# A change to a kernel

A Trainium2 kernel in raw Bass. Each change is traced through the code before it is run; then its result is given, and at the end why.

## The inputs

From the reference program:

~~~python
kernel_name = 'mk_adaln_d2_jaxref_r4_989a66'
~~~

The reference program's inputs, by name, type and shape:

~~~text
L0_attn_x: float32 [8, 1024, 256]
L0_attn_W_qkv: float32 [256, 768]
L0_attn_W_out: float32 [256, 256]
L0_ffn_w_gate: float32 [704, 256]
L0_ffn_w_up: float32 [704, 256]
L0_ffn_w_down: float32 [256, 704]
L0_c: float32 [8, 256]
L0_wmod: float32 [256, 1536]
L1_attn_W_in: float32 [1024, 256]
L1_attn_conv_w: float32 [512, 1, 4]
L1_attn_conv_b: float32 [512]
L1_attn_W_x: float32 [96, 512]
L1_attn_W_dt: float32 [512, 64]
L1_attn_b_dt: float32 [512]
L1_attn_log_A: float32 [512, 16]
L1_attn_D_param: float32 [512]
L1_attn_W_out: float32 [256, 512]
L1_attn_ln_w: float32 [256]
L1_attn_ln_b: float32 [256]
L1_ffn_base_W: float32 [256, 256]
L1_ffn_base_b: float32 [256]
L1_ffn_shared_A: float32 [16, 256]
L1_ffn_shared_B: float32 [256, 16]
L1_ffn_routed_A: float32 [6, 16, 256]
L1_ffn_routed_B: float32 [6, 256, 16]
L1_ffn_router_W: float32 [6, 256]
L1_ffn_router_b: float32 [6]
L1_c: float32 [8, 256]
L1_wmod: float32 [256, 1536]
~~~

## The kernel

This version passes the check below. Parts that the changes do not touch are left out, as marked.

~~~python
import math
from contextlib import ExitStack
import numpy as np
import concourse.bass as bass
from concourse import mybir
F32 = mybir.dt.float32
BF16 = mybir.dt.bfloat16
I32 = mybir.dt.int32
ALU = mybir.AluOpType
ACT = mybir.ActivationFunctionType
AX = mybir.AxisListType
P = 128
T, D = 1024, 256
KD = D // P
QT = T // P
NH, HD = 16, 16
CH = 512
CT = CH // P
HG = 4
NG = NH // HG
VW = 32
NPART = 3
NPROD = 6
NROW = NPROD * HD
KROWS = NROW + 2 * NPART
MASKED = -1.0e30
EPS = 1e-5
SA, CA, GA, SB, CB, GB = range(6)
Q_PARTS = (0, 0, 1, 0, 2, 1)
K_PARTS = (0, 1, 0, 2, 0, 1)
class At:
    def __init__(self, base, unroll, k):
        self.base, self.unroll, self.k = base, unroll, k
    def back(self, n):
        return At(self.base, self.unroll, self.k - n)
    def times(self, n, c=0):
        if isinstance(self.base, int):
            return n * (self.base * self.unroll + self.k) + c
        assert n * self.k + c >= 0
        return self.base * (n * self.unroll) + (n * self.k + c)
    def over(self, n, m=1, c=0):
        assert self.unroll % n == 0
        v = m * (self.k // n) + c
        if isinstance(self.base, int):
            return self.base * (m * self.unroll // n) + v
        assert v >= 0
        return self.base * (m * self.unroll // n) + v
def wait(eng, sem, value):
    if not isinstance(value, int) or value > 0:
        eng.wait_ge(sem, value)
def wait_before(eng, sem, value, passed):
    wait(eng, sem, value)
    if not isinstance(value, int):
        eng.sem_inc(passed, 1)
# ... lines 55 to 58 left out
def pipeline(eng, step, total, unroll, first, lag):
# ... lines 60 to 62 left out
    if loops > 0:
        with eng.Fori(0, loops) as base:
            for k in range(first, first + unroll):
                step(At(base, unroll, k), True, first)
    for s in range(first + loops * unroll, total + lag):
        step(At(s // unroll, unroll, s % unroll), s < total, s)
def setup(nc, A, S, K):
    sems = []
    with ExitStack() as local:
        def sb(name, shape, dt=F32):
            return local.enter_context(nc.sbuf_tensor(name, shape, dt))
        def sem(name):
            sems.append(nc.alloc_semaphore(name=name))
            return sems[-1]
        B = A["L0_c"].shape[0]
        psT = [local.enter_context(nc.psum_tensor(f"psT{i}", [P, 512], F32)) for i in range(4)]
        psM = local.enter_context(nc.psum_tensor("psM", [B, 3, 512], F32))
        ct = sb("ct", [P, 2, KD, B])
        sct = sb("sct", [P, 2, KD, B])
        wmod = sb("wmod", [P, 2, KD, 6 * D])
        mod = sb("mod_sb", [B, 2, 6, D])
        sgn = sb("sgn", [B, 2, 2, D])
        c_in, w_in, silu_done, mm_done, mod_raw, mod_sgn, mod_abs, mod_done, mod_st = (
            sem(n) for n in ("c_in", "wmod_in", "silu_c", "mod_mm", "mod_raw", "mod_sgn", "mod_abs", "mod_done", "mod_st"))
        id_set, id_done, tr_done, ev_done = sem("id_set"), sem("id_done"), sem("col_tr"), sem("col_ev")
        alp = K["alp"]
        al, alr, one = sb("al", [P, P]), sb("alr", [P, 2, P]), sb("one", [P, 1])
        al_in, al_step, one_set, ones = sem("al_in"), sem("al_step"), sem("one_set"), sem("ones")
        block = local.enter_context(nc.Block())
        @block.sync
        def _(sp):
            with nc.allow_non_contiguous_dma(reason="a few thousand elements, once"):
                for l in range(2):
                    for k in range(KD):
                        sp.dma_start(ct[:, l, k, :], A[f"L{l}_c"][:, k * P:(k + 1) * P].rearrange("b p -> p b")).then_inc(c_in, 16)
            sp.dma_start(al[:, :], A["alibi"]).then_inc(al_in, 16)
            for l in range(2):
                sp.dma_start(wmod[:, l, :, :], A[f"L{l}_wmod"].rearrange("(k p) n -> p k n", p=P)).then_inc(w_in, 16)
            sp.wait_ge(mod_done, 4)
            sp.dma_start(S["mod"], mod[:, :, :, :]).then_inc(mod_st, 16)
            sp.wait_ge(ones, 2)
            sp.wait_ge(al_step, 5)
            sp.wait_ge(mod_st, 16)
        @block.gpsimd
        def _(pool):
# ... lines 108 to 123 stand in the diff
            act.activation(sct[:, :, :, :], ct[:, :, :, :], ACT.Silu).then_inc(silu_done, 1)
            act.wait_ge(one_set, 1)
            for rows in (K["QS"], K["KS"]):
                rows = rows[NROW:KROWS, :, :, :].rearrange("p g h t -> p (g h t)")
                act.activation(rows, one[NROW:KROWS, :].to_broadcast(rows.shape), ACT.Copy).then_inc(ones, 1)
        @block.tensor
        def _(pe):
            pe.wait_ge(silu_done, 1)
            pe.wait_ge(w_in, 32)
            pe.wait_ge(id_done, 1)
            for l in range(2):
                wait(pe, mod_raw, l)
                for n in range(3):
                    for k in range(KD):
                        last = pe.matmul(psM[:, n, :], sct[:, l, k, :], wmod[:, l, k, n * 512:(n + 1) * 512],
                                         start=(k == 0), stop=(k == KD - 1))
                last.then_inc(mm_done, 1)
            pe.wait_ge(mod_done, 4)
            j = 0
            for (l, v) in ((0, SA), (0, CA), (1, SB), (1, CB)):
                for k in range(KD):
                    if j >= 4:
                        pe.wait_ge(ev_done, j - 3)
                    pe.transpose(psT[j % 4][:, 0:B], mod[:, l, v, k * P:(k + 1) * P], K["ident"][0:B, 0:B]).then_inc(tr_done, 1)
                    j += 1
        @block.vector
        def _(dve):
            dve.memset(one[:, :], 1.0).then_inc(one_set, 1)
            dve.wait_ge(al_in, 16)
            dve.tensor_copy(alp[:, 0, :], al[:, :]).then_inc(al_step, 1)
            dve.wait_ge(al_step, 1)
            dve.tensor_tensor(alr[:, 0, :], al[:, :], alp[:, 0, :], ALU.subtract).then_inc(al_step, 1)
            dve.wait_ge(al_step, 2)
            dve.tensor_copy(alp[:, 1, :], alr[:, 0, :]).then_inc(al_step, 1)
            dve.wait_ge(al_step, 3)
            dve.tensor_tensor(alr[:, 1, :], alr[:, 0, :], alp[:, 1, :], ALU.subtract).then_inc(al_step, 1)
            dve.wait_ge(al_step, 4)
            dve.tensor_copy(alp[:, 2, :], alr[:, 1, :]).then_inc(al_step, 1)
            for l in range(2):
# ... lines 163 to 167 left out
                dve.tensor_scalar(sgn[:, l, :, :], gates, 0.0, 2.0, ALU.is_ge, ALU.mult).then_inc(mod_sgn, 1)
# ... lines 169 to 182 left out
def load_unit(sp, S, K, g, b):
    for j in range(NPROD):
        for dst, parts, off in ((K["QS"], Q_PARTS, 0), (K["KS"], K_PARTS, D)):
            src = S["parts"][parts[j], off + g * HG * HD:off + (g + 1) * HG * HD, bass.ds(b * T, T)]
            sp.dma_start(dst[j * HD:(j + 1) * HD, g, :, :], src.rearrange("(h c) t -> c h t", c=HD)).then_inc(S["unit_in"][g], 16)
    sp.dma_start(K["V"][:, g, :, :], S["v"][bass.ds(b * T, T), g * HG * VW:(g + 1) * HG * VW].rearrange("(t p) c -> p t c", p=P)).then_inc(S["unit_in"][g], 16)
def project_qkv(nc, A, S, K):
    sems = []
    with ExitStack() as local:
        def sb(name, shape, dt=F32):
            return local.enter_context(nc.sbuf_tensor(name, shape, dt))
        def ps(name, shape, dt=F32):
            return local.enter_context(nc.psum_tensor(name, shape, dt))
        def sem(name):
            sems.append(nc.alloc_semaphore(name="a_" + name))
            return sems[-1]
        B = A["L0_attn_x"].shape[0]
        total = B * T // CH
# ... lines 201 to 211 left out
        part = sb("a_part", [P, 2, NPART, 4, CH], BF16)
# ... lines 213 to 222 left out
        passed = sem("passed")
        stored, half_set, ones_set = [sem("stored0"), sem("stored1")], sem("half"), sem("ones")
# ... lines 225 to 230 left out
        def _(sp):
# ... lines 232 to 236 left out
            def step(f, g, c):
# ... lines 238 to 241 left out
                if f is not None and isinstance(f.base, int) and f.base == 0 and f.k == 1:
                    for g_ in range(NG):
                        for p in range(NPART):
                            sp.dma_start(K["KS"][NROW + p:NROW + p + 1, g_, :, :], K["alp"][g_ * HG * QT:(g_ + 1) * HG * QT, p, :]).then_inc(S["alp_put"], 16)
# ... lines 246 to 249 left out
                if c is not None:
                    sl = c.k % 2
                    tokens = bass.ds(c.times(CH), CH)
                    wait_before(sp, lo_done, c.times(4, 4), passed)
# ... lines 254 to 263 left out
        def _(dve):
# ... lines 265 to 269 left out
            def step(f, g, c):
# ... lines 271 to 279 left out
                if f is not None:
# ... lines 281 to 286 left out
                    wait_before(dve, rs_done, f.times(1, -1), passed)
# ... lines 288 to 322 left out
        def _(act):
            act.wait_ge(ones_set, 4)
            def coarse(c, m):
                wait(act, qk_done, c.times(4, m + 1))
                act.activation(part[:, c.k % 2, 0, m, :], qk[:, m, :], ACT.Copy, scale=HD ** -0.5 if m < 2 else 1.0).then_inc(hi_done, 1)
            def middle(c, m):
                wait(act, rest_done, c.times(4, m + 1))
                act.activation(part[:, c.k % 2, 1, m, :], rest[:, m, :], ACT.Copy).then_inc(mid_done, 1)
            def step(f, g, c):
# ... lines 332 to 347 left out
                if c is not None:
# ... lines 349 to 352 left out
                    act.activation(v[:, c.k % 2, :, :, 0:HD], vp[:, :, :].rearrange("p t (h c) -> p t h c", c=HD), ACT.Copy).then_inc(v_done, 1)
# ... lines 354 to 383 left out
def bank_pieces(last):
    pieces = []
    for i in range(QT):
        W = (QT - i) * P
        parts = [(0, CH), (1, W - CH)] if W > CH else [(0, W)]
        for c, w in parts:
            n = HG // 2 if last and i == QT - 1 else CH // w
            pieces += [(i, c, range(h, h + n), w) for h in range(0, HG, n)]
    return pieces
def attend(nc, A, S, K):
    sems = []
    with ExitStack() as local:
        def sb(name, shape, dt=F32):
            return local.enter_context(nc.sbuf_tensor(name, shape, dt))
        def ps(name, shape, dt=F32):
            return local.enter_context(nc.psum_tensor(name, shape, dt))
        def sem(name):
            sems.append(nc.alloc_semaphore(name="b_" + name))
            return sems[-1]
        B = A["L0_attn_x"].shape[0]
        NQ = HG * QT
        total = B * NG
        R0 = NROW
        NDMA = 2 * NPROD + 1
        RING = 3
        QS, KS, V = K["QS"], K["KS"], K["V"]
        Pr = sb("b_P", [P, 2, HG, T])
        Ps = sb("b_Ps", [P, 2, HG, 2 * P])
        SMALL = QT - 2
        G = sb("b_G", [P, 2, NQ])
        Gc = sb("b_Gc", [P, 2, 2, NQ])
        MAXES, EXPS = bank_pieces(True), bank_pieces(False)
        NM, NE_ = len(MAXES), len(EXPS)
        assert NM % RING == 0 and NE_ + 1 == NM
        G_AT = 4
        gT = sb("b_gT", [NQ, 2, P])
        gp = sb("b_gp", [NQ, 2, NPART, P], BF16)
        gr = sb("b_gr", [NQ, 2, P])
        OT = sb("b_OT", [P, T])
        O = sb("b_O", [P, QT, D])
        rden = sb("b_rden", [P, QT, HG])
        pS = ps("b_pS", [P, RING, CH])
        pT = ps("b_pT", [P, RING, CH])
        pO = ps("b_pO", [P, T])
        s_in = S["unit_in"]
        alp_put = S["alp_put"]
        sems += s_in + [alp_put]
# ... lines 431 to 437 stand in the diff
            def at(n):
                return At(n // NG, NG, n % NG) if n < total else None
            step(at(0), None)
            step(at(1), None)
            step(at(2), at(0))
            with eng.Fori(0, B - 1) as base:
                for k in range(1, NG + 1):
                    step(At(base, NG, k + 2), At(base, NG, k))
            for u in range((B - 1) * NG + 1, total):
                step(at(u + 2), at(u))
        def is_first(u):
            return isinstance(u.base, int) and u.base == 0 and u.k == 0
        def joined_before(m, u):
            if m is not None:
                return None if is_first(m) else m.back(1)
            n = u.base * NG + u.k + 1
            return At(n // NG, NG, n % NG) if n < total else None
# ... lines 455 to 460 stand in the diff
        @block.sync
        def _(sp):
            for half in range(2):
                sp.sem_inc(o_st[half], 16)
            def load(m):
                wait(sp, pv_done, m.times(QT, -QT * (NG - 1)))
                load_unit(sp, S, K, m.k % NG, m.over(NG))
            def put_maxima(m):
                g, sl = m.k % NG, m.k % 2
                wait(sp, g_parts, m.times(1, 1))
                for p in range(NPART):
                    sp.dma_start(QS[R0 + NPART + p:R0 + NPART + p + 1, g, :, :], gp[:, sl, p, :]).then_inc(g_put[g], 16)
            def store(u):
                if u.k % 2:
                    half, b = u.k % NG // 2, u.over(NG)
                    wait(sp, o_done, u.times(1, 1))
                    sp.dma_start(S["o"][bass.ds(b * T, T), half * P:(half + 1) * P].rearrange("(t p) c -> p t c", p=P),
                                 O[:, :, half * P:(half + 1) * P]).then_inc(o_st[half], 16)
            def step(m, u):
                if m is not None and (not isinstance(m.base, int) or m.base * NG + m.k + 1 < total):
                    load(At(m.base, NG, m.k + 1))
                joined = joined_before(m, u)
                if joined is not None:
                    put_maxima(joined)
# ... lines 485 to 492 left out
        def _(pool):
            def split(m):
                g, sl = m.k % NG, m.k % 2
                if not (isinstance(m.base, int) and m.base * NG + m.k < 2):
                    wait(pool, g_put[(m.k - 2) % NG], m.back(2).over(NG, 16 * NPART, 16 * NPART))
                wait_before(pool, g_ev, m.times(1, 1), passed)
                pool.tensor_copy(gp[:, sl, 0, :], gT[:, sl, :]).then_inc(g_step, 1)
                wait(pool, g_step, m.times(3, 1))
                pool.tensor_tensor(gr[:, sl, :], gT[:, sl, :], gp[:, sl, 0, :], ALU.subtract).then_inc(g_step, 1)
                wait_before(pool, g_step, m.times(3, 2), passed)
# ... lines 503 to 512 stand in the diff
            pe.wait_ge(alp_put, 16 * NPART * NG)
            def scores(u, j):
                g, (i, c, heads, w) = u.k % NG, EXPS[j]
                kt = QT - 1 - i
                place = j if j < G_AT else j + 1
                wait(pe, p_done, u.times(NE_, sum((r if r < G_AT else r + 1) <= place - RING for r in range(NE_)) if place >= RING else j - RING + 1))
                if place == G_AT % RING:
                    wait(pe, g_ev, u.times(1, 1))
                if place == G_AT + RING:
                    after = 2 if not isinstance(u.base, int) or u.base * NG + u.k + 1 < total else 1
# ... lines 523 to 532 stand in the diff
                wait(pe, s_max, m.times(NM, j - RING + 1))
                first = qt * P + c * CH
                for n, h in enumerate(heads):
                    p = pS[:, j % RING, n * w:(n + 1) * w]
                    last = pe.matmul(p, QS[0:R0 + NPART, g, h, qt * P:(qt + 1) * P], KS[0:R0 + NPART, g, h, first:first + w], start=True, stop=(c > 0))
                    if c == 0:
                        last = pe.matmul(p[:, 0:P], K["ident_bf"][:, :], K["mask_qk"][:, :], start=False, stop=True)
                last.then_inc(s_mm, 1)
# ... lines 541 to 547 stand in the diff
                for h in range(HG):
                    last = pe.matmul(pO[h * VW:(h + 1) * VW, c * CH:c * CH + w], V[:, g, kt, h * VW:(h + 1) * VW],
                                     weights(i, h, c, w), start=(i == 0), stop=(i == QT - 1), skip_group_check=True)
                if (c + 1) * CH >= (kt + 1) * P:
                    last.then_inc(pv_done, 1)
            def turn_maxima(m, u):
                wait(pe, g_joined, m.times(1, 1))
                if u is not None:
                    wait(pe, p_done, u.times(NE_, G_AT - RING + 1))
                pe.transpose(pT[0:NQ, G_AT % RING, 0:P], G[:, m.k % 2, :], K["ident"][:, :]).then_inc(g_tr, 1)
            def turn(u):
                wait(pe, oT_out, u.times(1, 1))
                for t in range(QT):
                    last = pe.transpose(pO[:, t * P:(t + 1) * P], OT[:, t * P:(t + 1) * P], K["ident"][:, :])
# ... lines 562 to 564 left out
            def step(m, u):
                turned, joined = turned_before(u), joined_before(m, u)
                if m is not None:
                    wait(pe, s_in[m.k % NG], m.over(NG, 16 * NDMA, 16 * NDMA))
                if u is not None:
                    wait(pe, g_put[u.k % NG], u.over(NG, 16 * NPART, 16 * NPART))
                for j in range(NM):
                    if j == G_AT and joined is not None:
                        turn_maxima(joined, u)
                    if u is not None and j < NE_:
# ... lines 575 to 588 left out
        def _(act):
            def lift(u):
                wait(act, pv_done, u.times(QT, QT))
                wait(act, o_tr, u.times(1, 0))
                act.activation(OT[:, :], pO[:, :], ACT.Copy).then_inc(oT_out, 1)
            def lift_maxima(m):
                wait(act, g_tr, m.times(1, 1))
                wait(act, g_parts, m.times(1, -1))
                act.activation(gT[:, m.k % 2, :], pT[0:NQ, G_AT % RING, 0:P], ACT.Copy).then_inc(g_ev, 1)
            def step(m, u):
                turned, joined = turned_before(u), joined_before(m, u)
                for j in range(NE_):
                    if j == G_AT:
                        if turned is not None:
                            lift(turned)
                        if joined is not None:
                            lift_maxima(joined)
                    if u is not None:
                        i, c, heads, w = EXPS[j]
                        place = j if j < G_AT else j + 1
                        wait(act, t_mm, u.times(NE_, j + 1))
                        t = Ps[:, i - SMALL, :, :] if i >= SMALL else Pr[:, i % 2, :, :]
                        act.activation(t[:, heads[0]:heads[-1] + 1, c * CH:c * CH + w],
                                       pT[:, place % RING, 0:len(heads) * w].rearrange("p (h w) -> p h w", w=w), ACT.Exp).then_inc(p_done, 1)
# ... lines 613 to 615 left out
        def _(dve):
            dve.memset(Gc[:, :, :, :], -MASKED).then_inc(gc_set, 1)
            dve.wait_ge(gc_set, 1)
            def normalise(u):
# ... lines 620 to 626 left out
                dve.tensor_tensor(O[:, :, g * HG * HD:(g + 1) * HG * HD].rearrange("p t (h c) -> p t h c", h=HG), o[:, :, :, 0:HD],
                                  rden[:, :, :].unsqueeze(3).to_broadcast([P, QT, HG, HD]), ALU.mult).then_inc(o_done, 1)
# ... lines 629 to 647 left out
KF = -(-FF // P)
FR = FF - (KF - 1) * P
# ... lines 650 to 656 left out
def prepare(nc, A, S, K):
    sems = []
    with ExitStack() as local:
        def sb(name, shape, dt=F32):
            return local.enter_context(nc.sbuf_tensor("w_" + name, shape, dt))
        def sem(name):
            sems.append(nc.alloc_semaphore(name="w_" + name))
            return sems[-1]
        gate, up, down = sb("gate", [P, KF, D]), sb("up", [P, KF, D]), sb("down", [P, KD, FF])
        w_in, w_x, w_dt = sb("win", [P, 8, D]), sb("wx", [96, 512]), sb("wdt", [P, 4, 64])
        w_out, base, acat = sb("wout", [P, KD, 512]), sb("base", [P, KD, D]), sb("acat", [118, D])
# ... lines 668 to 695 left out
        for n, w in enumerate((gate, up)):
            for r in range(KF):
                rows = P if r < KF - 1 else FR
# ... lines 699 to 706 left out
        def _(sp):
# ... lines 708 to 719 left out
            sp.dma_start(base[:, :, :], A["L1_ffn_base_W"].rearrange("(r p) k -> p r k", p=P)).then_inc(turn_in, 16)
# ... lines 721 to 729 left out
        def _(pe):
            pe.wait_ge(turn_in, 16 * (14 + KD * NQB))
            for j, (src, dst) in enumerate(turns):
# ... lines 733 to 736 left out
                rows, cols = src.shape
                pe.transpose(psT[j % 8][0:cols, 0:rows], src, K["ident"][0:rows, 0:rows]).then_inc(tr, 1)
        @block.scalar
        def _(act):
            for j, (src, dst) in enumerate(turns):
                rows, cols = src.shape
# ... lines 743 to 746 left out
                act.activation(dst, turned, ACT.Copy).then_inc(ev, 1)
# ... lines 748 to 778 left out
def feed_forward(nc, A, S, K):
    sems = []
    with ExitStack() as local:
        def sb(name, shape, dt=F32):
            return local.enter_context(nc.sbuf_tensor("c_" + name, shape, dt))
        def ps(name, shape):
            return local.enter_context(nc.psum_tensor("c_" + name, shape, F32))
        def sem(name):
            sems.append(nc.alloc_semaphore(name="c_" + name))
            return sems[-1]
# ... lines 789 to 791 left out
        XS, OS = 16, 4
# ... lines 793 to 814 left out
        stored, passed = [sem(f"stored{i}") for i in range(XS)], sem("passed")
# ... lines 816 to 824 left out
        def _(sp):
            sp.dma_start(w_o[:, :, :], A["L0_attn_W_out"].rearrange("(k p) n -> p k n", p=P)).then_inc(w_in, 16)
            def load(n):
                if n.k % QT == 0:
                    wait(sp, h_done, n.times(1, -QT))
                    sp.dma_start(mrow[:, n.k // QT % 2, :, :].rearrange("p v d -> p (v d)"),
                                 S["mod"][bass.ds(n.over(QT), 1), 0, GA:GB, :].rearrange("b v d -> b (v d)").to_broadcast([P, 3 * D])).then_inc(m_in[n.k // QT % 2], 16)
# ... lines 832 to 835 left out
            def step(a, e, n_, d, b, h_, q, c, o_):
                if a is not None:
# ... lines 838 to 843 left out
                    if a.k % QT == 2:
                        m = a.back(2)
                        wait(sp, x2_d, m.times(1, -QT))
                        sp.dma_start(gbrow[:, m.k // QT % 2, :], S["mod"][bass.ds(m.over(QT), 1), 0, GB, :].to_broadcast([P, D])).then_inc(gb_in[m.k // QT % 2], 16)
# ... lines 848 to 901 left out
        def _(act):
            act.wait_ge(half_s, 4)
            def step(a, e, n_, d, b, h_, q, c, o_):
# ... lines 905 to 910 left out
                if a is not None:
                    wait(act, o_tr, a.times(1, 1))
                    wait(act, wo_mm, a.times(1, -1))
                    act.activation(oT[:, a.k % 2, :, :], p_tr[:, 0, :, :], ACT.Copy).then_inc(oT_done, 1)
                if b is not None:
                    wait(act, gu_mm, b.times(1, -1))
                    act.activation(xqT[:, b.k % 2, :, :], p_tr[:, 1, :, :], ACT.Copy).then_inc(xqT_d, 1)
# ... lines 918 to 921 left out
                if c is not None:
# ... lines 923 to 926 left out
                    act.activation(hqT[0:FR, c.k % 2, 5, :], p_hT[0:FR, 1, P:2 * P], ACT.Copy).then_inc(hqT_d, 1)
# ... lines 928 to 975 left out
        def _(dve):
            def step(a, e, n_, d, b, h_, q, c, o_):
# ... lines 978 to 1022 left out
                if o_ is not None:
                    wait(dve, gb_in[o_.k // QT % 2], o_.over(2 * QT, 16, 16))
                    wait(dve, dn_mm, o_.times(1, 1))
                    wait(dve, x2_d, o_.times(1, -1))
                    dve.tensor_tensor(out_g[:, so, :], p_dn[:, :], gbrow[:, o_.k // QT % 2, :], ALU.mult).then_inc(og_d, 1)
# ... lines 1028 to 1030 left out
                if a is not None:
                    wait(dve, m_in[a.k // QT % 2], a.over(2 * QT, 16, 16))
# ... lines 1033 to 1035 left out
                if e is not None:
                    wait(dve, st_done, e.times(1, 1))
                    wait_before(dve, rs_done, e.times(1, -1), passed)
# ... lines 1039 to 1046 left out
DN, NS, DR, TAPS = 512, 16, 64, 4
# ... lines 1048 to 1058 left out
HS, BG = 4, 4
def state_space(nc, A, S, K):
    sems = []
    with ExitStack() as local:
        def sb(name, shape, dt=F32):
            return local.enter_context(nc.sbuf_tensor("d_" + name, shape, dt))
        def ps(name, shape):
            return local.enter_context(nc.psum_tensor("d_" + name, shape, F32))
        def sem(name):
            sems.append(nc.alloc_semaphore(name="d_" + name))
            return sems[-1]
# ... lines 1070 to 1092 left out
        stat, rs_step, rs, xn1, h_mul, h1_d, xn2, h1_st, passed = (
            sem(n) for n in ("stat", "rs_step", "rs", "xn1", "h_mul", "h1", "xn2", "h1_st", "passed"))
# ... lines 1095 to 1120 left out
        def _(sp):
# ... lines 1122 to 1133 left out
            def spread_b(at, g):
                rows = S["bs"][g * BG:(g + 1) * BG, tokens(at)]
                sp.dma_start(Bn[:, g % 2, :, :], rows.rearrange("(o n) t -> o n t", o=1).to_broadcast([P, BG, CH])).then_inc(b_in[g % 2], 16)
            def load(f):
                if f.k % 2 == 0:
                    wait_before(sp, h1_d, f.times(1, -2), passed)
                    sp.dma_start(mrow[:, f.k // 2 % 2, SA:CA + 1, :].rearrange("p v d -> p (v d)"),
                                 S["mod"][bass.ds(f.over(2), 1), 1, SA:CA + 1, :].rearrange("b v d -> b (v d)").to_broadcast([P, 2 * D])).then_inc(m_in[f.k // 2 % 2], 16)
                wait_before(sp, front_mm, f.times(NF, TR + KD - NF), passed)
                sp.dma_start(x[:, :, :], tiles(S["x2"][tokens(f), :])).then_inc(x_in, 16)
            def step(at, is_front, s):
# ... lines 1145 to 1147 left out
                if c is not None:
                    wait_before(sp, dBu_d, c.times(2 * NS, 2 * BG), passed)
                    spread_b(c, 2)
                if f is not None:
                    wait_before(sp, h1_d, f.times(1, 1), passed)
# ... lines 1153 to 1156 left out
                if q is not None:
                    wait_before(sp, act_read, q.times(NF, WX + 1), passed)
                    sp.dma_start(S["bs"][:, tokens(q)], xb[DR:DR + NS, :]).then_inc(b_st, 16)
                    wait_before(sp, b_st, q.times(16, 16), passed)
                    if c is not None:
                        wait_before(sp, dBu_d, c.times(2 * NS, 6 * BG), passed)
                    spread_b(q, 0)
                if q is not None:
                    if c is not None:
                        wait_before(sp, dBu_d, c.times(2 * NS, 8 * BG), passed)
                    spread_b(q, 1)
                if e is not None:
                    wait_before(sp, x3_d, e.times(1, 1), passed)
                    sp.dma_start(tiles(S["x3"][tokens(e), :]), x2e[:, :, :]).then_inc(stored, 16)
                if c is not None:
                    wait_before(sp, stored, c.times(16), passed)
                    wait_before(sp, h1_st, c.times(16, 16), passed)
                    sp.dma_start(h1e[:, :, :], tiles(S["r"][tokens(c), :])).then_inc(e_in, 16)
                    sp.dma_start(x2e[:, :, :], tiles(S["x2"][tokens(c), :])).then_inc(e_in, 16)
                if f is not None and f.k % 2 == 0:
                    wait_before(sp, x3_d, f.times(1, -2), passed)
                    sp.dma_start(mrow[:, f.k // 2 % 2, GA, :], S["mod"][bass.ds(f.over(2), 1), 1, GA, :].to_broadcast([P, D])).then_inc(g_in[f.k // 2 % 2], 16)
# ... lines 1179 to 1181 left out
        def _(pe):
            pe.wait_ge(set_up, 1)
            def spread_c(c, n):
# ... lines 1185 to 1189 left out
                else:
                    wait(pe, hC_dve, c.times(len(DVE_C), sum(i < n for i in DVE_C)))
                pe.matmul(pC[:, :], pick[:, NS + n:NS + n + 1].to_broadcast([96, P]), bc[:, c.k % 2, :], start=True, stop=True).then_inc(c_mm, 1)
            def spread(c, e, n):
# ... lines 1194 to 1197 left out
                if n == 2 and c is not None:
                    wait(pe, silu_u, c.times(1, 1))
                    wait_before(pe, yz_d, c.times(1, 0), passed)
# ... lines 1201 to 1206 left out
            def sum_state(c, n):
                if n in POOL_C:
                    wait_before(pe, hC_pool, c.times(len(POOL_C), POOL_C.index(n) + 1), passed)
                else:
                    wait_before(pe, hC_dve, c.times(len(DVE_C), DVE_C.index(n) + 1), passed)
# ... lines 1212 to 1280 left out
        def _(act):
# ... lines 1282 to 1289 left out
            def keep_last(c, n):
                wait(act, scanned, c.times(NS * MD, MD * n + MD))
                act.activation(last_h[:, n, :, :], h[:, n % HS, :, CH - 1:CH], ACT.Copy).then_inc(last_put, 1)
            def evacuate_c(c, n):
# ... lines 1294 to 1296 left out
                act.activation(Cn[:, j % 2, :], pC[:, :], ACT.Copy).then_inc(c_ev, 1)
# ... lines 1298 to 1329 left out
            def inner(q, m):
# ... lines 1331 to 1333 left out
                act.activation(xi[:, m, TAPS - 1:], p, ACT.Copy).then_inc(act_read, 1)
# ... lines 1335 to 1349 left out
            def gate(q, m):
# ... lines 1351 to 1353 left out
                act.activation(z[:, q.k % 2, m, :], p, ACT.Copy).then_inc(act_read, 1)
            def take_x(q):
                wait(act, lo_d, q.times(1, 0))
                wait(act, b_st, q.times(16, 0))
                act.activation(xb[:, :], bank(q, WX)[0:96, :], ACT.Copy).then_inc(act_read, 1)
            def split_hi(q):
                wait(act, act_read, q.times(NF, WX + 1))
                wait(act, c_mm, q.times(NS, -NS))
                act.activation(bc[DR:96, q.k % 2, :], xb[DR:96, :], ACT.Copy).then_inc(hi_d, 1)
            def split_mid(q):
                wait(act, rest_d, q.times(1, 1))
                act.activation(mid[DR:96, :], rest[DR:96, :], ACT.Copy).then_inc(mid_d, 1)
                wait(act, mid_d, q.times(1, 1))
                act.activation(bc[32:DR, q.k % 2, :], mid[DR:96, :], ACT.Copy).then_inc(mid_put, 1)
# ... lines 1368 to 1395 left out
        def _(pool):
            pool.wait_ge(set_up, 1)
            def weigh(c, n):
# ... lines 1399 to 1403 left out
                pool.tensor_tensor(h[:, n % HS, :, :], h[:, n % HS, :, :], Cn[:, j % 2, :].unsqueeze(1).to_broadcast([P, MD, CH]), ALU.mult).then_inc(hC_pool, 1)
            def unit(c, e, n):
# ... lines 1406 to 1412 left out
                for j in range(2):
                    wait(pool, scanned, c.times(NS * MD, MD * (n - 2) + 2 * j + 2))
                    pool.tensor_tensor(dBu[:, n % 2, 2 * j:2 * j + 2, :], dtu[:, c.k % 2, 2 * j:2 * j + 2, :],
                                       Bn[:, n // BG % 2, n % BG, :].unsqueeze(1).to_broadcast([P, 2, CH]), ALU.mult).then_inc(dBu_d, 1)
# ... lines 1417 to 1445 left out
        def _(dve):
            for t, value in ((half, -0.5), (eps, EPS), (minus, -1.0), (growth, GROWTH), (v_max, V_MAX)):
                dve.memset(t[:, :], value).then_inc(const, 1)
            for i in range(3):
                dve.tensor_copy(pick[32 * i:32 * i + 32, :], K["ident_bf"][0:32, 0:32]).then_inc(const, 1)
            for i in range(NQB):
                dve.tensor_copy(eye[i * QB:(i + 1) * QB, :], K["ident"][0:QB, 0:QB]).then_inc(const, 1)
# ... lines 1453 to 1455 left out
            for m in range(MD):
                dve.tensor_scalar(diag[:, m, :], eye[:, :], Dp[:, m, :], None, ALU.mult).then_inc(const, 1)
                for j in range(TAPS):
                    dve.tensor_scalar(cdiag[:, m, j, :], K["ident"][:, :], conv_w[:, m, j:j + 1], None, ALU.mult).then_inc(const, 1)
# ... lines 1460 to 1475 left out
            def weigh(c, n):
# ... lines 1477 to 1480 left out
                dve.tensor_tensor(h[:, n % HS, :, :], h[:, n % HS, :, :], pC[:, :].unsqueeze(1).to_broadcast([P, MD, CH]), ALU.mult).then_inc(hC_dve, 1)
# ... lines 1482 to 1486 left out
            def stats(f, j):
# ... lines 1488 to 1497 left out
                wait_before(dve, rs, f.times(2, j - 1), passed)
# ... lines 1499 to 1511 left out
            def split_rest(q):
                rows = slice(DR, 96)
# ... lines 1514 to 1516 left out
                dve.tensor_tensor(rest[rows, :], xb[rows, :], bc[rows, q.k % 2, :], ALU.subtract).then_inc(rest_d, 1)
            def split_lo(q):
                rows = slice(DR, 96)
                wait(dve, mid_d, q.times(1, 1))
                wait(dve, rest_d, q.times(1, 1))
                dve.tensor_tensor(bc[0:32, q.k % 2, :], rest[rows, :], mid[rows, :], ALU.subtract).then_inc(lo_d, 1)
# ... lines 1523 to 1539 left out
def experts(nc, A, S, K):
    sems = []
    with ExitStack() as local:
        def sb(name, shape, dt=F32):
            return local.enter_context(nc.sbuf_tensor("e_" + name, shape, dt))
        def ps(name, shape):
            return local.enter_context(nc.psum_tensor("e_" + name, shape, F32))
        def sem(name):
            sems.append(nc.alloc_semaphore(name="e_" + name))
            return sems[-1]
        B = A["L0_attn_x"].shape[0]
        total = B * T // CH
        XS, HS_, GS = 8, 4, 4
# ... lines 1553 to 1575 left out
        def _(sp):
            sp.dma_start(rb[:, :], A["L1_ffn_router_b"].rearrange("(o e) -> o e", o=1).to_broadcast([P, NE])).then_inc(rb_in, 16)
            def load(n):
                wait(sp, stored[n % XS], n // XS * 16)
                sp.dma_start(x[:, n % XS, :, :], S["x3"][n * CH:(n + 1) * CH, :].rearrange("(t p) d -> p t d", p=P)).then_inc(x_in[n % XS], 16)
                if n % 2 == 0:
                    wait(sp, og_d, n - 2 * (GS - 1))
                    sp.dma_start(gate[:, n // 2 % GS, :], S["mod"][n // 2:n // 2 + 1, 1, GB, :].to_broadcast([P, D])).then_inc(g_in[n // 2 % GS], 16)
# ... lines 1584 to 1628 left out
        def _(act):
            def step(f, g_, d, c):
# ... lines 1631 to 1633 left out
                if c is not None:
                    wait(act, hw_tr, c + 1)
                    wait(act, o_mm, c - 1)
                    act.activation(hwT[:, c % 2, :], p_hw[0:NHW, :], ACT.Copy).then_inc(hwT_d, 1)
# ... lines 1638 to 1664 left out
        def _(dve):
# ... lines 1666 to 1674 left out
            def step(f, g_, d, c):
# ... lines 1676 to 1686 left out
                if d is not None:
                    wait(dve, a_mm, d + 1)
                    wait(dve, ex_d, d)
                    dve.tensor_tensor(lg[:, :, :], p_a[:, d % 2, :, NA:NA + NE], rb[:, :].unsqueeze(1).to_broadcast([P, CT, NE]), ALU.add).then_inc(soft, 1)
# ... lines 1691 to 1728 left out
                if d is not None:
# ... lines 1730 to 1744 left out
                    dve.tensor_tensor(hw[:, d % 2, :, RK:NA].rearrange("p t (e r) -> p t e r", r=RK), p_a[:, d % 2, :, RK:NA].rearrange("p t (e r) -> p t e r", r=RK),
                                      w[:, :, :].unsqueeze(3).to_broadcast([P, CT, NE, RK]), ALU.mult).then_inc(hw_d, 1)
                if c is not None:
# ... lines 1748 to 1750 left out
                    dve.tensor_tensor(og[:, c % 2, :, :], p_o[:, :, :], gate[:, c // 2 % GS, :].unsqueeze(1).to_broadcast([P, CT, D]), ALU.mult).then_inc(og_d, 1)
# ... lines 1752 to 1757 left out
def build(nc, A, out):
    B = A["L0_attn_x"].shape[0]
    S = {"out": out.rearrange("b t d -> (b t) d")}
    for name, shape, dt in (("mod", [B, 2, 6, D], F32), ("parts", [NPART, 2 * D, B * T], BF16), ("v", [B * T, NH * VW], F32),
                            ("o", [B * T, D], F32), ("x2", [B * T, D], F32), ("x3", [B * T, D], F32), ("r", [B * T, D], F32), ("bs", [NS, B * T], F32)):
        S[name] = nc.dram_tensor("scratch_" + name, shape, dt, kind="Internal").ap()
# ... lines 1764 to 1770 stand in the diff
            S["unit_in"] = [nc.alloc_semaphore(name=f"unit_in{g}") for g in range(NG)]
            S["alp_put"] = nc.alloc_semaphore(name="alp_put")
            setup(nc, A, S, K)
            project_qkv(nc, A, S, K)
            attend(nc, A, S, K)
        K.update(kept(ctx, {"w_inT": ([P, KD, 2 * DN], F32), "w_xT": ([P, MD, DR + 2 * NS], F32), "w_dtT": ([DR, DN], F32), "w_outT": ([P, MD, D], F32),
                            "baseT": ([P, KD, D], F32), "acatT": ([P, KD, NA + NE], F32), "bcatT": ([NHW, D], F32)}))
        with ExitStack() as first:
            K.update(kept(first, {"guT": ([P, KD, 2 * FF], F32), "downT": ([P, KF, D], F32)}))
# ... lines 1780 to 1783 left out
def alibi_rows():
    slopes = np.array([2.0 ** (-8.0 * (h + 1) / NH) for h in range(NH)], dtype=np.float32).astype(np.float64)
    return (-slopes[:, None] * (np.arange(T) - T // 2)[None, :]).reshape(NH * QT, P).astype(np.float32)
# ... lines 1787 to 1793 left out
    shape = given["L0_attn_x"].shape
# ... lines 1795 to 1803 left out
~~~

## The check

Each version is built for the chip and then run in the instruction-level simulator with its race detector on. The run must end, and the outputs must be finite and agree with the reference within bounds. A version can fail by a data race, a semaphore race, a deadlock, NaN or inf, wrong values, a read of memory that it has not written, or a refusal by the build. The simulator fills memory that was never written with NaN and refuses most reads of bytes that still belong to an earlier tile.

## Change 1, to the kernel above

~~~diff
--- before.py
+++ after.py
@@ -108,16 +108,13 @@
             pool.memset(K["ident"][:, :], 0.0).then_inc(id_set, 1)
             pool.memset(K["ident_bf"][:, :], 0.0).then_inc(id_set, 1)
             pool.memset(K["mask_qk"][:, :], 0.0).then_inc(id_set, 1)
-            pool.memset(K["mask_kq"][:, :], 0.0).then_inc(id_set, 1)
-            pool.wait_ge(id_set, 4)
+            pool.wait_ge(id_set, 3)
             for t in ("ident", "ident_bf"):
                 pool.affine_select(out=K[t][:, :], in_=K[t][:, :], compare_op=ALU.not_equal, fill=1.0,
                                    base=0, pattern=[[-1, P]], channel_multiplier=1).then_inc(id_done, 1)
             pool.affine_select(out=K["mask_qk"][:, :], in_=K["mask_qk"][:, :], compare_op=ALU.is_ge, fill=MASKED,
                                base=0, pattern=[[1, P]], channel_multiplier=-1).then_inc(id_done, 1)
-            pool.affine_select(out=K["mask_kq"][:, :], in_=K["mask_kq"][:, :], compare_op=ALU.is_ge, fill=MASKED,
-                               base=0, pattern=[[-1, P]], channel_multiplier=1).then_inc(id_done, 1)
-            pool.wait_ge(id_done, 4)
+            pool.wait_ge(id_done, 3)
         @block.scalar
         def _(act):
             act.wait_ge(c_in, 16 * 2 * KD)
@@ -431,7 +428,7 @@
         s_mm, s_max, g_tr, g_ev, g_step, g_joined, gc_set, g_parts = (
             sem(n) for n in ("s_mm", "s_max", "g_tr", "g_ev", "g_step", "g_joined", "gc_set", "g_parts"))
         g_put = [sem(f"g_put{g}") for g in range(NG)]
-        t_mm, p_done, pv_done, passed = sem("t_mm"), sem("p_done"), sem("pv_done"), sem("passed")
+        t_mm, p_done, p_masked, pv_done, passed = sem("t_mm"), sem("p_done"), sem("p_masked"), sem("pv_done"), sem("passed")
         oT_out, o_tr, r_done, o_done, o_st = sem("oT_out"), sem("o_tr"), sem("r_done"), sem("o_done"), [sem("o_st0"), sem("o_st1")]
         block = local.enter_context(nc.Block())
         def units(eng, step):
@@ -455,6 +452,11 @@
         def turned_before(u):
             return None if u is None or is_first(u) else u.back(1)
         LAST = At(B - 1, NG, NG - 1)
+        def is_diagonal(piece):
+            i, c, heads, w = piece
+            return c * CH + w == (QT - i) * P
+        DIAGONALS = [j for j in range(NE_) if is_diagonal(EXPS[j])]
+        ND = len(DIAGONALS)
         def weights(i, h, c, w):
             t = Ps[:, i - SMALL, h, :] if i >= SMALL else Pr[:, i % 2, h, :]
             return t[:, c * CH:c * CH + w]
@@ -503,10 +505,20 @@
                 pool.tensor_copy(gp[:, sl, 1, :], gr[:, sl, :]).then_inc(g_step, 1)
                 wait(pool, g_step, m.times(3, 3))
                 pool.tensor_tensor(gp[:, sl, 2, :], gr[:, sl, :], gp[:, sl, 1, :], ALU.subtract).then_inc(g_parts, 1)
+            def drop_masked(u, j):
+                i, c, heads, w = EXPS[j]
+                t = Ps[:, i - SMALL, :, :] if i >= SMALL else Pr[:, i % 2, :, :]
+                own = t[:, heads[0]:heads[-1] + 1, c * CH + w - P:c * CH + w]
+                wait_before(pool, p_done, u.times(NE_, j + 1), passed)
+                pool.affine_select(out=own, in_=own, compare_op=ALU.is_ge, fill=0.0,
+                                   base=0, pattern=[[0, len(heads)], [-1, P]], channel_multiplier=1).then_inc(p_masked, 1)
             def step(m, u):
                 joined = joined_before(m, u)
-                if joined is not None:
-                    split(joined)
+                for j in range(NE_):
+                    if j == G_AT and joined is not None:
+                        split(joined)
+                    if u is not None and j in DIAGONALS:
+                        drop_masked(u, j)
             units(pool, step)
         @block.tensor
         def _(pe):
@@ -523,10 +535,7 @@
                     wait(pe, g_ev, u.times(1, after))
                 for n, h in enumerate(heads):
                     p = pT[:, place % RING, n * w:(n + 1) * w]
-                    diagonal = c * CH + w == (kt + 1) * P
-                    last = pe.matmul(p, KS[0:KROWS, g, h, kt * P:(kt + 1) * P], QS[0:KROWS, g, h, c * CH:c * CH + w], start=True, stop=not diagonal)
-                    if diagonal:
-                        last = pe.matmul(p[:, w - P:w], K["ident_bf"][:, :], K["mask_kq"][:, :], start=False, stop=True)
+                    last = pe.matmul(p, KS[0:KROWS, g, h, kt * P:(kt + 1) * P], QS[0:KROWS, g, h, c * CH:c * CH + w], start=True, stop=True)
                 last.then_inc(t_mm, 1)
             def scores_for_max(m, j):
                 g, (qt, c, heads, w) = m.k % NG, MAXES[j]
@@ -541,7 +550,7 @@
             def values(u, i, c):
                 g, kt = u.k % NG, QT - 1 - i
                 if c == 0:
-                    wait(pe, p_done, u.times(NE_, sum(piece[0] <= i for piece in EXPS)))
+                    wait(pe, p_masked, u.times(ND, sum(EXPS[j][0] <= i for j in DIAGONALS)))
                     if i == 0:
                         wait(pe, o_done, u.times(1, 0))
                 w = min(CH, (kt + 1) * P - c * CH)
@@ -1764,7 +1773,7 @@
     with ExitStack() as ctx:
         def kept(stack, shapes):
             return {n: stack.enter_context(nc.sbuf_tensor(n, shape, dt)) for n, (shape, dt) in shapes.items()}
-        K = kept(ctx, {"ident": ([P, P], F32), "ident_bf": ([P, P], BF16), "mask_qk": ([P, P], BF16), "mask_kq": ([P, P], BF16),
+        K = kept(ctx, {"ident": ([P, P], F32), "ident_bf": ([P, P], BF16), "mask_qk": ([P, P], BF16),
                        "sa0": ([P, KD, B], F32), "ca0": ([P, KD, B], F32), "sb1": ([P, KD, B], F32), "cb1": ([P, KD, B], F32)})
         with ExitStack() as rows:
             K.update(kept(rows, {"QS": ([P, NG, HG, T], BF16), "KS": ([P, NG, HG, T], BF16), "V": ([P, NG, QT, HG * VW], F32), "alp": ([P, NPART, P], BF16)}))
~~~

### Trace

1. Hunks in order.
 - setup, pool: the `mask_kq` memset and select go; the `id_set` wait goes 4 to 3, the `id_done` wait 4 to 3.
 - attend: new semaphore `p_masked`.
 - attend: `is_diagonal`, `DIAGONALS`, `ND` over `EXPS`.
 - pool: `drop_masked` runs `affine_select` in place on `Pr`/`Ps`, fill 0.0, and increments `p_masked`; `split` moves to j == `G_AT`.
 - tensor `scores`: the mask matmul into `pT` goes; each score matmul stops its own group.
 - tensor `values`: the wait on `p_done` becomes one on `p_masked`.
 - build: `mask_kq` leaves `K`.

2. Setup counts. Three memsets give `id_set` 3, and the selects give 2 + 1 = 3 on `id_done`. Both waits match. The PE waits for `id_done` 1 and reads `ident`, the first select's output; that line is unchanged. Both users of `mask_kq` in the printed code are removed. SBUF shrinks by 256 bytes per partition.

3. Pieces. `bank_pieces(False)` gives i=0: 4+4, i=1: 4+4, i=2: 4+2, i=3: 4+1, i=4: 4, i=5: 4, i=6: 2, i=7: 1. NE_ = 38 and NM = 39, which fits `NM % RING == 0` and `NE_ + 1 == NM`. Diagonal pieces satisfy c*512 + w == (8-i)*128: j 4-7, 12-15, 20-21, 26, 27-30, 31-34, 35-36, 37, so ND = 22. The c=0 pieces of i=0..3 are not diagonal, as 512 is not 1024, 896, 768 or 640.

4. Could `values` now read a c=0 piece that ACT has not finished? For i=0 it waits for 4 on `p_masked`. The fourth increment follows the pool's wait for `p_done` 8, which covers j=0..7. For i=1 it waits for 8, after `p_done` 16; for i=3, 11, after `p_done` 27; for i=7, 22, after `p_done` 38. The last piece of every i is diagonal, and ACT is strict FIFO. The chain ACT to pool to PE covers every read.

5. Can ACT overwrite `Pr[:, i % 2]` while the pool still edits it? ACT writes i+2 after `wait(act, t_mm, ...)`. The PE waits on `p_masked` in `values(u, i)`, and its later score matmul increments `t_mm` after that if `values(i)` comes before the scores of i+2. The loop that places `values` is left out. The same order already had to protect the PE's read of that slot, and the pool's edit precedes that read through `p_masked`. The printed lines show no new hole. Across units `p_masked` totals 22 per unit, and `u.times(ND, ...)` agrees.

6. Deadlock through the moved `split`? No diagonal has j < 4, so within a step `split(joined)` still precedes every mask. It needs `g_ev`, from `lift_maxima`, which ACT does at j == 4 before its exp of piece 4; that needs `g_tr` from `turn_maxima`, which waits for `p_done` only up to 4 - 3 + 1 = 2. Its `g_put` wait refers to `m.back(2)`, put two steps earlier. The new dependence is that `split` follows the previous step's 22 masks, which need only that step's exps, from scores of a unit whose `g_put` was already started by an earlier split. In the first two steps u is None, so the pool only splits. In the last ones `joined_before(None, u)` gives None past total and the masks run alone. No cycle appears among the printed lines.

7. Operands of the select. `own` is SBUF fp32, [128, heads, 128], so GpSimd touches no PSUM. The pattern `[[0, len(heads)], [-1, P]]` has matching counts. Each Q7 core edits its own 16 partitions, and no pool instruction reads another core's result here. `passed` is incremented as in `split`.

8. Selection geometry. Partitions are keys of tile kt = 7-i. The last 128 columns of the piece are queries kt*128 onwards, since c*CH + w = (kt+1)*128. The value is key - query; where it is negative the element becomes 0. That is the removed `mask_kq` triangle, and it agrees with `mask_qk`, which keeps key >= query. The final weights are right if the select replaces instead of multiplying.

9. The removed matmul also kept masked elements away from Exp: they reached it as about -1e30 and became 0. What reaches Exp now? The score matmul over `KROWS` adds the `alp` rows of `KS` and the maxima in the `QS` rows. `alibi_rows` gives `-slopes * (t - 512)` per key, so the bias falls as the key index grows. Head 0 has slope 2^-0.5 = 0.7071.

10. The maxima come from `scores_for_max`, where `mask_qk` still excludes keys below the query. So the subtracted maximum covers only keys k >= q. A masked key k < q carries a bias larger than the key at q by slope*(q-k). Inside a diagonal tile q-k reaches 127, which gives 0.7071*127 = 89.80.

11. Does that overflow fp32? The limit for exp is ln(3.4028e38) = 88.72. Distance 127 gives 89.80, distance 126 gives 89.10, distance 125 gives 88.39. The data term is s(q,k) minus the maximum of s(q,k') - 0.7071*(k'-q) over k' >= q. If the scores are small it is about 0, and distances 127 and 126 overflow. If they spread by about 1, it is roughly -0.6 with a spread above 1, and there are 8 tiles per batch with 1 pair at 127, 2 at 126, 3 at 125 and 4 at 124. Some pair crosses 88.72 for practically any drawn input. Head 1 has slope 0.5, maximum 63.5, and is safe.

12. Is there a clamp? The printed activation is `ACT.Exp` straight from `pT` into `Pr`/`Ps`, fp32, with no minimum. Head 0 is in group g=0, so its first diagonal piece, j=4 of unit 0 (key tile 7), already contains the distance-127 pair. ACT writes +Inf there, before `drop_masked` can run. The Trainium skill gives exp(+Inf) = +Inf and calls `exp` overflowing far positive; it names no finite clamp for exp.

13. The select then writes 0 over the Inf, so PE `values` would read finite numbers and the outputs could be right. Still, Inf is a written intermediate, and the check counts inf met on the way if the simulator inspects instruction results. That is the remaining uncertainty.

14. Weighing. Counts, chains, geometry and space close. The one fault is the Exp of unmasked head 0 elements up to about e^89.8, met in the first attended unit on every schedule. The forecast is an infinity on the way, in the activation that writes `Pr`. A pass would need the simulator to tolerate that Inf until `affine_select` replaces it.

Verdict before the run: it produces NaN or inf (chance of passing: 24 in 100).

### Result

The version produced NaN or inf.

~~~text
NonfiniteError: dt.float32@b_pT_set+1024:[[1536, 128], [1, 512]]_acted has 3 nonfinite elements, 0.00457763671875%
~~~

## Trying a fix

Steps 9 to 12 found this fault. The message's `acted` set is the `ACT.Exp` result read from `b_pT` at [128, 512], and its 3 nonfinite elements fit the few distance 125 to 127 pairs of head 0. A common negative exponent offset, which `normalise` cancels, supplies the missing headroom.

~~~diff
--- before.py
+++ after.py
@@ -410,4 +410,5 @@
         G = sb("b_G", [P, 2, NQ])
         Gc = sb("b_Gc", [P, 2, 2, NQ])
+        lower = sb("b_lower", [P, 1])
         MAXES, EXPS = bank_pieces(True), bank_pieces(False)
         NM, NE_ = len(MAXES), len(EXPS)
@@ -429,4 +430,5 @@
             sem(n) for n in ("s_mm", "s_max", "g_tr", "g_ev", "g_step", "g_joined", "gc_set", "g_parts"))
         g_put = [sem(f"g_put{g}") for g in range(NG)]
+        lower_set = sem("lower_set")
         t_mm, p_done, p_masked, pv_done, passed = sem("t_mm"), sem("p_done"), sem("p_masked"), sem("pv_done"), sem("passed")
         oT_out, o_tr, r_done, o_done, o_st = sem("oT_out"), sem("o_tr"), sem("r_done"), sem("o_done"), [sem("o_st0"), sem("o_st1")]
@@ -597,4 +599,5 @@
         @block.scalar
         def _(act):
+            act.wait_ge(lower_set, 1)
             def lift(u):
                 wait(act, pv_done, u.times(QT, QT))
@@ -619,9 +622,10 @@
                         t = Ps[:, i - SMALL, :, :] if i >= SMALL else Pr[:, i % 2, :, :]
                         act.activation(t[:, heads[0]:heads[-1] + 1, c * CH:c * CH + w],
-                                       pT[:, place % RING, 0:len(heads) * w].rearrange("p (h w) -> p h w", w=w), ACT.Exp).then_inc(p_done, 1)
+                                       pT[:, place % RING, 0:len(heads) * w].rearrange("p (h w) -> p h w", w=w), ACT.Exp, bias=lower[:, :]).then_inc(p_done, 1)
             units(act, step)
             lift(LAST)
         @block.vector
         def _(dve):
+            dve.memset(lower[:, :], -16.0).then_inc(lower_set, 1)
             dve.memset(Gc[:, :, :, :], -MASKED).then_inc(gc_set, 1)
             dve.wait_ge(gc_set, 1)
~~~

The largest bias excess, 89.80, becomes 73.80, which leaves 14.92 below 88.72 for the data term. Every kept weight shrinks by e^-16, and the ratio of weighted sum to denominator keeps its value. ACT waits once for the bias tile, whose memset waits for nothing. The risks are a larger score spread, an epsilon in the left-out lines of `normalise`, and a race in the new mask path that the infinity hid. Chance of passing: 77 in 100.

The patched version passed the check.

The run confirms that with `bias=lower[:, :]` every Exp result stays finite and that `p_masked` and the mask path pass. It tested the drawn inputs in the simulator; the patched version was not run on a chip. The patch cures the fault while the data term of a masked element stays below the 14.92 of headroom, and it keeps the whole change; larger scores could overflow again. It gives up 16 of exponent range for small weights. That `normalise` cancels the offset rests on left-out lines, though the agreeing outputs bear it out.

## Why change 1 failed

The deciding rule is fp32 arithmetic in the code: a maximum taken over the allowed keys bounds only their exponents. A masked key may exceed it by slope times distance plus a difference of scores, and the limit for an fp32 exp is ln(FLT_MAX) = 88.72. Before the change, the matmul with `K["mask_kq"]` added `MASKED` in `pT` ahead of `ACT.Exp`.

On a chip the select would likely replace the Inf before `values` reads it; this was not run.

The trace in hindsight. The forecast was right, and steps 9 to 12 decided it. Step 2: "Both users of `mask_kq`" miscounts; three instructions named it, the memset, the select and the matmul, and all three are removed. Step 6: "In the first two steps u is None, so the pool only splits" is false for the first, where `joined_before` returns None and the pool does nothing. Its "In the last ones" holds for the last step alone: in the step before it m is also None, but `joined_before` gives unit total - 1 and the pool still splits.
Step 13's doubt is settled: the simulator stops at the Exp result, before the select. Step 5 leaned on the left-out loop that places `values`, and step 6's verdict covered printed lines only.

To carry over. When a mask applied before Exp is moved to after it, bound the exponent of every masked element that still reaches Exp against the limit of the output type, 88.72 for fp32. If the subtracted maximum excludes those elements, the bound is their largest bias excess, here the steepest slope times the largest masked distance, plus the spread of the scores.
